# Last chunk of the DLRM tower handled tile by tile: separate scratch, reused SBUF and full-fp32 MLP operands

A Trainium2 kernel in raw Bass, reviewed for correctness before it was run.

## The reference

~~~python
import numpy as np
import jax
import jax.numpy as jnp
def _softmax(x, axis=-1):
    return jax.nn.softmax(x, axis=axis)
def _gelu(x):
    return jax.nn.gelu(x, approximate=True)
def _silu(x):
    return jax.nn.silu(x)
def _sigmoid(x):
    return jax.nn.sigmoid(x)
def _layernorm(x, axis=-1, eps=1e-05):
    m = jnp.mean(x, axis=axis, keepdims=True)
    v = jnp.var(x, axis=axis, keepdims=True)
    return (x - m) / jnp.sqrt(v + eps)
def _scatter_add(tgt, idx, src, axis=0):
    return tgt.at[idx].add(src)
def _segment_sum(src, seg, n):
    return jax.ops.segment_sum(src, seg, n)
kernel_name = 'mk_dlrm_tower_d1_rec_r8_109305'
def setup_inputs(seed: int=0):
    np.random.seed(seed)
    _w = jnp.asarray
    def _rec_inputs():
        import jax
        import jax.numpy as jnp
        _tk = jax.random.key(seed)
        ids = jnp.stack([jax.random.randint(jax.random.fold_in(_tk, 200 + f), (2048,), 0, v, jnp.int32) for f, v in enumerate([1250, 1250, 12500, 12500, 12500, 12500, 1250, 1250, 1000, 1000, 1000, 125000, 1250, 1000, 1250, 1250, 12500, 12500, 1250, 1000, 12500, 1000, 12500, 1250, 1250, 1250])], axis=1)
        tbl_0 = 0.05 * jax.random.normal(jax.random.fold_in(_tk, 500 + 0), (1250, 128), jnp.float32)
        tbl_1 = 0.05 * jax.random.normal(jax.random.fold_in(_tk, 500 + 1), (1250, 128), jnp.float32)
        tbl_2 = 0.05 * jax.random.normal(jax.random.fold_in(_tk, 500 + 2), (12500, 128), jnp.float32)
        tbl_3 = 0.05 * jax.random.normal(jax.random.fold_in(_tk, 500 + 3), (12500, 128), jnp.float32)
        tbl_4 = 0.05 * jax.random.normal(jax.random.fold_in(_tk, 500 + 4), (12500, 128), jnp.float32)
        tbl_5 = 0.05 * jax.random.normal(jax.random.fold_in(_tk, 500 + 5), (12500, 128), jnp.float32)
        tbl_6 = 0.05 * jax.random.normal(jax.random.fold_in(_tk, 500 + 6), (1250, 128), jnp.float32)
        tbl_7 = 0.05 * jax.random.normal(jax.random.fold_in(_tk, 500 + 7), (1250, 128), jnp.float32)
        tbl_8 = 0.05 * jax.random.normal(jax.random.fold_in(_tk, 500 + 8), (1000, 128), jnp.float32)
        tbl_9 = 0.05 * jax.random.normal(jax.random.fold_in(_tk, 500 + 9), (1000, 128), jnp.float32)
        tbl_10 = 0.05 * jax.random.normal(jax.random.fold_in(_tk, 500 + 10), (1000, 128), jnp.float32)
        tbl_11 = 0.05 * jax.random.normal(jax.random.fold_in(_tk, 500 + 11), (125000, 128), jnp.float32)
        tbl_12 = 0.05 * jax.random.normal(jax.random.fold_in(_tk, 500 + 12), (1250, 128), jnp.float32)
        tbl_13 = 0.05 * jax.random.normal(jax.random.fold_in(_tk, 500 + 13), (1000, 128), jnp.float32)
        tbl_14 = 0.05 * jax.random.normal(jax.random.fold_in(_tk, 500 + 14), (1250, 128), jnp.float32)
        tbl_15 = 0.05 * jax.random.normal(jax.random.fold_in(_tk, 500 + 15), (1250, 128), jnp.float32)
        tbl_16 = 0.05 * jax.random.normal(jax.random.fold_in(_tk, 500 + 16), (12500, 128), jnp.float32)
        tbl_17 = 0.05 * jax.random.normal(jax.random.fold_in(_tk, 500 + 17), (12500, 128), jnp.float32)
        tbl_18 = 0.05 * jax.random.normal(jax.random.fold_in(_tk, 500 + 18), (1250, 128), jnp.float32)
        tbl_19 = 0.05 * jax.random.normal(jax.random.fold_in(_tk, 500 + 19), (1000, 128), jnp.float32)
        tbl_20 = 0.05 * jax.random.normal(jax.random.fold_in(_tk, 500 + 20), (12500, 128), jnp.float32)
        tbl_21 = 0.05 * jax.random.normal(jax.random.fold_in(_tk, 500 + 21), (1000, 128), jnp.float32)
        tbl_22 = 0.05 * jax.random.normal(jax.random.fold_in(_tk, 500 + 22), (12500, 128), jnp.float32)
        tbl_23 = 0.05 * jax.random.normal(jax.random.fold_in(_tk, 500 + 23), (1250, 128), jnp.float32)
        tbl_24 = 0.05 * jax.random.normal(jax.random.fold_in(_tk, 500 + 24), (1250, 128), jnp.float32)
        tbl_25 = 0.05 * jax.random.normal(jax.random.fold_in(_tk, 500 + 25), (1250, 128), jnp.float32)
        _rk = jax.random.fold_in(_tk, 7)
        r_dense_features = -0.000520686 + 1.00062 * jax.random.normal(jax.random.fold_in(_rk, 101), (2048, 128), jnp.float32)
        W_top1 = 0.0405887 * jax.random.normal(jax.random.fold_in(_tk, 801), (607, 512), jnp.float32)
        W_top2 = 0.0441942 * jax.random.normal(jax.random.fold_in(_tk, 802), (512, 256), jnp.float32)
        W_top3 = 0.0625 * jax.random.normal(jax.random.fold_in(_tk, 803), (256, 1), jnp.float32)
        b_top1 = jnp.zeros((512,), jnp.float32)
        b_top2 = jnp.zeros((256,), jnp.float32)
        return (r_dense_features, ids, tbl_0, tbl_1, tbl_2, tbl_3, tbl_4, tbl_5, tbl_6, tbl_7, tbl_8, tbl_9, tbl_10, tbl_11, tbl_12, tbl_13, tbl_14, tbl_15, tbl_16, tbl_17, tbl_18, tbl_19, tbl_20, tbl_21, tbl_22, tbl_23, tbl_24, tbl_25, W_top1, b_top1, W_top2, b_top2, W_top3)
    r_dense_features, ids, tbl_0, tbl_1, tbl_2, tbl_3, tbl_4, tbl_5, tbl_6, tbl_7, tbl_8, tbl_9, tbl_10, tbl_11, tbl_12, tbl_13, tbl_14, tbl_15, tbl_16, tbl_17, tbl_18, tbl_19, tbl_20, tbl_21, tbl_22, tbl_23, tbl_24, tbl_25, W_top1, b_top1, W_top2, b_top2, W_top3 = _rec_inputs()
    def _L0_rec_setup():
        import jax, jax.numpy as jnp
        import numpy as np
        F = 26
        B, D = (2048, 128)
        _IU0, _IU1 = np.triu_indices(F + 1, k=1)
        _IU0 = jnp.asarray(_IU0)
        _IU1 = jnp.asarray(_IU1)
        key = jax.random.key(seed)
        k1, k2 = jax.random.split(key)
        dense_features = jax.random.normal(k1, (B, D), dtype=jnp.float32)
        sparse_features = jax.random.normal(k2, (B, F, D), dtype=jnp.float32)
        return {'dense_features': dense_features, 'sparse_features': sparse_features}
    _L0_rec_all = _L0_rec_setup()
    _L0_rec_in = {k: v for k, v in _L0_rec_all.items() if k in ()}
    del _L0_rec_all
    return {'r_dense_features': r_dense_features, 'ids': ids, 'tbl_0': tbl_0, 'tbl_1': tbl_1, 'tbl_2': tbl_2, 'tbl_3': tbl_3, 'tbl_4': tbl_4, 'tbl_5': tbl_5, 'tbl_6': tbl_6, 'tbl_7': tbl_7, 'tbl_8': tbl_8, 'tbl_9': tbl_9, 'tbl_10': tbl_10, 'tbl_11': tbl_11, 'tbl_12': tbl_12, 'tbl_13': tbl_13, 'tbl_14': tbl_14, 'tbl_15': tbl_15, 'tbl_16': tbl_16, 'tbl_17': tbl_17, 'tbl_18': tbl_18, 'tbl_19': tbl_19, 'tbl_20': tbl_20, 'tbl_21': tbl_21, 'tbl_22': tbl_22, 'tbl_23': tbl_23, 'tbl_24': tbl_24, 'tbl_25': tbl_25, 'W_top1': W_top1, 'b_top1': b_top1, 'W_top2': W_top2, 'b_top2': b_top2, 'W_top3': W_top3}
def reference(r_dense_features, ids, tbl_0, tbl_1, tbl_2, tbl_3, tbl_4, tbl_5, tbl_6, tbl_7, tbl_8, tbl_9, tbl_10, tbl_11, tbl_12, tbl_13, tbl_14, tbl_15, tbl_16, tbl_17, tbl_18, tbl_19, tbl_20, tbl_21, tbl_22, tbl_23, tbl_24, tbl_25, W_top1, b_top1, W_top2, b_top2, W_top3):
    import jax
    import jax.numpy as jnp
    def _L0_rec_ref(dense_features, sparse_features):
        import jax, jax.numpy as jnp
        import numpy as np
        F = 26
        B, D = (2048, 128)
        _IU0, _IU1 = np.triu_indices(F + 1, k=1)
        _IU0 = jnp.asarray(_IU0)
        _IU1 = jnp.asarray(_IU1)
        combined = jnp.concatenate([dense_features[:, None, :], sparse_features], axis=1)
        interactions = jnp.einsum('bfd,bgd->bfg', combined, combined)
        interactions_flat = interactions[:, _IU0, _IU1]
        return jnp.concatenate([dense_features, interactions_flat], axis=1)
    e = jnp.stack([tbl_0[ids[:, 0]], tbl_1[ids[:, 1]], tbl_2[ids[:, 2]], tbl_3[ids[:, 3]], tbl_4[ids[:, 4]], tbl_5[ids[:, 5]], tbl_6[ids[:, 6]], tbl_7[ids[:, 7]], tbl_8[ids[:, 8]], tbl_9[ids[:, 9]], tbl_10[ids[:, 10]], tbl_11[ids[:, 11]], tbl_12[ids[:, 12]], tbl_13[ids[:, 13]], tbl_14[ids[:, 14]], tbl_15[ids[:, 15]], tbl_16[ids[:, 16]], tbl_17[ids[:, 17]], tbl_18[ids[:, 18]], tbl_19[ids[:, 19]], tbl_20[ids[:, 20]], tbl_21[ids[:, 21]], tbl_22[ids[:, 22]], tbl_23[ids[:, 23]], tbl_24[ids[:, 24]], tbl_25[ids[:, 25]]], axis=1)
    z = _L0_rec_ref(r_dense_features, e)
    z = z.reshape(z.shape[0], -1)
    h = jnp.concatenate([z, r_dense_features], axis=1)
    h = jnp.maximum(h @ W_top1 + b_top1, 0.0)
    h = jnp.maximum(h @ W_top2 + b_top2, 0.0)
    y = h @ W_top3
    return y
_drawn_inputs = setup_inputs
def setup_inputs(seed=0):
    import zlib
    import numpy as np
    out = dict(_drawn_inputs(seed))
    spreads = {'b_top1': (0.0, 0.1), 'b_top2': (0.0, 0.1)}
    factors = {}
    for name, (base, spread) in spreads.items():
        noise = np.random.default_rng([zlib.crc32(name.encode()), seed]).standard_normal(out[name].shape)
        drawn = base * np.exp(spread * noise) if base else spread * noise
        out[name] = jnp.asarray(drawn.astype(out[name].dtype))
    for name, factor in factors.items():
        out[name] = (out[name] * factor).astype(out[name].dtype)
    return out
~~~

## The kernel before

This version passed the check below.

~~~python
import numpy as np
import concourse.bass as bass
from concourse import mybir
from contextlib import ExitStack
F32 = mybir.dt.float32
F32R = mybir.dt.float32r
I32 = mybir.dt.int32
ACT = mybir.ActivationFunctionType
ALU = mybir.AluOpType
BATCH, DIM, TABLES = 2048, 128, 26
FEATURES = TABLES + 1
HID1, HID2 = 512, 256
PAIRS = FEATURES * (FEATURES - 1) // 2
P = 128
TILE, CHUNK_TILES, LAP_TILES = P, 2, 4
TILES = BATCH // TILE
CHUNK = TILE * CHUNK_TILES
CHUNKS = BATCH // CHUNK
LAPS = TILES // LAP_TILES
MEMBERS, GROUPS = 4, TILE // 4
CHUNK_GROUPS = GROUPS * CHUNK_TILES
GROUP_COLS = MEMBERS * FEATURES
BATCH_GROUPS = 4
GRAM_BATCHES = GROUPS // BATCH_GROUPS
PART_ROWS = 125
TURNS = [([8, 9], 8), ([10, 13], 8), ([19, 21], 8), ([0], 10)]
PICKED = [f for of_turn, _ in TURNS for f in of_turn]
PARTS_OF = {f: parts for of_turn, parts in TURNS for f in of_turn}
GATHERED = [f for f in range(TABLES) if f not in PICKED]
PLACE = {f: 1 + n for n, f in enumerate(GATHERED + PICKED)}
UNIT = 4
UNITS = [GATHERED[n:n + UNIT] for n in range(0, len(GATHERED), UNIT)]
NU = len(UNITS)
NT = len(TURNS)
MOST = max(len(of_turn) for of_turn, _ in TURNS)
PICK_ITEMS = [(turn, part) for turn, (_, parts) in enumerate(TURNS) for part in range(parts)]
PICKS = len(PICK_ITEMS)
PICK_END = [sum(parts for _, parts in TURNS[:turn + 1]) for turn in range(NT)]
PART_KINDS = sorted(set(PARTS_OF.values()))
RING = 3
PART_AT = {f: sum(PARTS_OF[g] for g in PICKED[:n]) for n, f in enumerate(PICKED)}
ALL_PARTS = sum(PARTS_OF[f] for f in PICKED)
SHIFTS = (FEATURES - 1) // 2
PAIR_TILES = 3
PAIR_F = FEATURES // PAIR_TILES
PAIR_ROWS = SHIFTS * PAIR_F
WRAP_F = FEATURES - SHIFTS
H1_TILES, H2_TILES = HID1 // P, HID2 // P
ACCS = H1_TILES + H2_TILES + 1
LAST_K = [PAIR_TILES] * H1_TILES + [H1_TILES - 1] * H2_TILES + [H2_TILES - 1]
MLP_ITEMS = [(acc, k) for acc in range(ACCS) for k in range(LAST_K[acc] + 1)]
SHIFTED = 24
FIRST_CUTS = dict(pick=[0, 7, 14, 21, 28, PICKS])
SECOND_CUTS = dict(gram=[0, 4, 8, 8, 8, GRAM_BATCHES], pick=[0, 4, 11, 18, 26, PICKS])
LATER_CUTS = [dict(gram=[0, 1, 3, 4, 6, GRAM_BATCHES], mlp=[0, 5, 10, 15, 20, SHIFTED]),
              dict(gram=[0, 0, 0, 2, 5, GRAM_BATCHES], pick=[0, 6, 13, 20, 27, PICKS],
                   mlp=[SHIFTED] + [len(MLP_ITEMS)] * 5),
              dict(gram=[0, 1, 3, 4, 6, GRAM_BATCHES], mlp=[0, 5, 10, 15, 20, len(MLP_ITEMS)]),
              dict(gram=[0, 0, 0, 2, 5, GRAM_BATCHES], pick=[0, 6, 13, 20, 27, PICKS])]
LAST_CUTS = dict(gram=[0, 0, 2, 6, 8, GRAM_BATCHES])
def merge(*lists):
    keyed = [((n + 0.5) / len(x), i, v) for i, x in enumerate(lists) for n, v in enumerate(x)]
    return [v for _, _, v in sorted(keyed, key=lambda k: k[:2])]
def events(t, j, u):
    cuts = (FIRST_CUTS if t == 0 else SECOND_CUTS if t == 1 else LAST_CUTS if t == TILES - 1
            else LATER_CUTS[j])
    items = dict(gram=range(GRAM_BATCHES), pick=range(PICKS), mlp=MLP_ITEMS)
    return [("unit", u)] + merge(*([(kind, n) for n in items[kind][at[u]:at[u + 1]]] for kind, at in cuts.items()))
def steps(emit, lap, tiles):
    for j in tiles:
        t = LAP_TILES * lap + j if isinstance(lap, int) else None
        for u in range(NU):
            for kind, which in events(t, j, u):
                if kind != "mlp" or t != 2:
                    emit(kind, which, lap, j)
def gram_tile(lap, j):
    return (lap, j - 1) if j else (lap - 1, LAP_TILES - 1)
def mlp_chunk(lap, j):
    return 2 * lap + j // 2 - 2
def pick_chunk(lap, j):
    return 2 * lap + (j + 1) // 2, (j + 1) // 2 % 2
def build(nc, ids, picked_ids, x_t, tables, w_pairs, w_dense_a, w_dense_b, b1, w2, b2, w3, eye, row_of, out):
    ids_t = ids.rearrange("(t p) f -> t p f", p=P)
    picked_ids_c = picked_ids.rearrange("n (c m) -> c n m", m=CHUNK)
    x_tiles = x_t.rearrange("d (t p) -> t d p", p=TILE)
    x_chunks = x_t.rearrange("d (c n) -> c d n", n=CHUNK)
    out_v = out.rearrange("(c j s q) o -> c o s j q", j=CHUNK_TILES, s=MEMBERS, q=GROUPS)
    scratch = nc.dram_tensor("gram_scratch", [2, FEATURES + SHIFTS, FEATURES, MEMBERS, CHUNK_GROUPS], F32).ap()
    with ExitStack() as ctx:
        def sb(name, shape, dt=F32):
            return ctx.enter_context(nc.sbuf_tensor(name, shape, dt))
        def pb(name):
            return ctx.enter_context(nc.psum_tensor(name, [P, 512], F32))
        def sem(name):
            return ctx.enter_context(nc.semaphore(name))
        index = sb("index", [P, LAP_TILES, TABLES], I32)
        rows = sb("rows", [P, 2, len(GATHERED), DIM])
        x_tile = sb("x_tile", [P, 2, TILE])
        emb = sb("emb", [P, LAP_TILES, GROUPS, MEMBERS, FEATURES])
        halves = sb("halves", [PART_ROWS, 2, ALL_PARTS * DIM], F32R)
        row_sb = sb("row_sb", [PART_ROWS, len(PART_KINDS), max(PART_KINDS)])
        picked_ids_sb = sb("picked_ids_sb", [PART_ROWS, len(PICKED), CHUNK], I32)
        one_hot = sb("one_hot", [PART_ROWS, RING, MOST * CHUNK], F32R)
        gram = sb("gram", [GROUP_COLS, GROUP_COLS, CHUNK_GROUPS])
        pairs = sb("pairs", [PAIR_ROWS, PAIR_TILES, MEMBERS, CHUNK_GROUPS])
        x_mlp = sb("x_mlp", [P, CHUNK])
        pair_halves = sb("pair_halves", [PAIR_ROWS, 2, PAIR_TILES, CHUNK], F32R)
        wp_halves = sb("wp_halves", [PAIR_ROWS, 2, PAIR_TILES, HID1], F32R)
        wx_sb = sb("wx_sb", [P, HID1])
        w2_sb = sb("w2_sb", [P, H1_TILES, HID2])
        w3_sb = sb("w3_sb", [P, H2_TILES])
        b1_sb = sb("b1_sb", [P, H1_TILES])
        b2_sb = sb("b2_sb", [P, H2_TILES])
        eye_sb = sb("eye_sb", [P, P])
        h1 = sb("h1", [P, H1_TILES, CHUNK])
        h2 = sb("h2", [P, H2_TILES, CHUNK])
        y_row = h2[0:1, 0, :]
        spare = emb[:, 1:4].rearrange("p j q s f -> p (j q s f)")
        raw_tables = [spare[0:PART_ROWS, PART_AT[f] * DIM:(PART_AT[f] + PARTS_OF[f]) * DIM] for f in PICKED]
        wxb_sb = spare[:, ALL_PARTS * DIM:ALL_PARTS * DIM + HID1]
        wp_at = ALL_PARTS * DIM + HID1
        wp_sb = spare[0:PAIR_ROWS, wp_at:wp_at + PAIR_TILES * HID1].rearrange("r (k n) -> r k n", k=PAIR_TILES)
        unit_ps = [pb(f"unit_ps{i}") for i in range(2)]
        gram_ps = [pb(f"gram_ps{i}") for i in range(2)]
        mlp_ps = [pb(f"mlp_ps{i}") for i in range(2)]
        turn_ps = [pb(f"turn_ps{i}") for i in range(2)]
        index_in = [sem(f"index_in{i}") for i in range(LAP_TILES)]
        x_in = [sem(f"x_in{i}") for i in range(2)]
        picked_in = [sem(f"picked_in{i}") for i in range(NT)]
        gathered = [[sem(f"gathered{i}_{u}") for u in range(NU)] for i in range(2)]
        table_in = [sem(f"table_in{n}") for n in range(len(PICKED))]
        high_split, low_split = sem("high_split"), sem("low_split")
        weights_in, row_in, eye_in = sem("weights_in"), sem("row_in"), sem("eye_in")
        dense_summed = sem("dense_summed")
        x_placed = sem("x_placed")
        unit_ready, unit_taken = sem("unit_ready"), sem("unit_taken")
        one_hot_ready, one_hot_used, turn_taken = sem("one_hot_ready"), sem("one_hot_used"), sem("turn_taken")
        gram_ready, gram_taken = sem("gram_ready"), sem("gram_taken")
        scratch_out = sem("scratch_out")
        x_mlp_in, pairs_in = sem("x_mlp_in"), [sem(f"pairs_in{k}") for k in range(PAIR_TILES)]
        wp_split, pairs_high_split, pairs_split = sem("wp_split"), sem("pairs_high_split"), sem("pairs_split")
        mlp_ready = sem("mlp_ready")
        h1_taken, h2_taken, y_taken, y_out = sem("h1_taken"), sem("h2_taken"), sem("y_taken"), sem("y_out")
        gram_left = sem("gram_left")
        units_opened, loads_opened = sem("units_opened"), sem("loads_opened")
        WEIGHT_DMAS, SCRATCH_DMAS = 7, 2 * MEMBERS
        def emb_place(j, place, n):
            return emb[:, j, :, :, place:place + n].rearrange("d q s f -> d f s q")
        def number(lap, j):
            return LAP_TILES * lap + j
        def table_half(half, n):
            at = PART_AT[PICKED[n]] * DIM
            return halves[:, half, at:at + PARTS_OF[PICKED[n]] * DIM]
        def early(lap, j, tiles):
            return isinstance(lap, int) and number(lap, j) < tiles
        block = ctx.enter_context(nc.Block())
        @block.sync
        def _(sp):
            def load_index(lap, j):
                t = number(lap, j)
                if not early(lap, j, LAP_TILES):
                    sp.wait_ge(unit_ready, NU * (t - LAP_TILES + 1))
                    sp.sem_inc(loads_opened, 1)
                sp.dma_start(index[:, j, :], ids_t[t]).then_inc(index_in[j], 16)
            def load_x(lap, j):
                t = number(lap, j)
                if not early(lap, j, 2):
                    sp.wait_ge(x_placed, t - 1)
                    sp.sem_inc(loads_opened, 1)
                sp.dma_start(x_tile[:, j % 2, :], x_tiles[t]).then_inc(x_in[j % 2], 16)
            def load_picked_ids(c):
                if not (isinstance(c, int) and c == 0):
                    sp.wait_ge(one_hot_ready, PICKS * c)
                    sp.sem_inc(loads_opened, 1)
                for turn, (of_turn, _) in enumerate(TURNS):
                    n0 = PICKED.index(of_turn[0])
                    n1 = n0 + len(of_turn)
                    sp.dma_start(picked_ids_sb[:, n0:n1, :], picked_ids_c[c][n0:n1].unsqueeze(0).broadcast_to(
                        [PART_ROWS, n1 - n0, CHUNK])).then_inc(picked_in[turn], 16)
            def bounce(c, i):
                sp.wait_ge(gram_taken, GRAM_BATCHES * CHUNK_TILES * (c + 1))
                sp.sem_inc(loads_opened, 1)
                for s in range(MEMBERS):
                    r = FEATURES * s
                    own = gram[r:r + FEATURES, r:r + FEATURES, :]
                    wrapped = gram[r:r + SHIFTS, r + WRAP_F:r + FEATURES, :]
                    sp.dma_start(scratch[i, 0:FEATURES, :, s, :], own).then_inc(scratch_out, 16)
                    sp.dma_start(scratch[i, FEATURES:FEATURES + SHIFTS, WRAP_F:, s, :],
                                 wrapped).then_inc(scratch_out, 16)
                sp.wait_ge(h1_taken, H1_TILES * c + 1)
                sp.sem_inc(loads_opened, 1)
                sp.dma_start(x_mlp[:, :], x_chunks[c]).then_inc(x_mlp_in, 16)
                sp.wait_ge(scratch_out, 16 * SCRATCH_DMAS * (c + 1))
                sp.sem_inc(gram_left, 1)
                row = FEATURES * MEMBERS * CHUNK_GROUPS
                for k in range(PAIR_TILES):
                    first = scratch[i, 1 + PAIR_F * k, PAIR_F * k, 0, :]
                    src = bass.AP(tensor=first.tensor, offset=first.offset,
                                  ap=[[row, SHIFTS], [row + MEMBERS * CHUNK_GROUPS, PAIR_F],
                                      [1, MEMBERS * CHUNK_GROUPS]])
                    sp.dma_start(pairs[:, k].rearrange("r s g -> r (s g)"), src).then_inc(pairs_in[k], 16)
                for k in range(PAIR_TILES):
                    sp.wait_ge(pairs_in[k], 16 * (c + 1))
                sp.sem_inc(loads_opened, 1)
            load_index(0, 0)
            load_x(0, 0)
            load_picked_ids(0)
            for n, f in enumerate(PICKED):
                sp.dma_start(raw_tables[n], tables[f].rearrange("(p r) d -> p (r d)", r=PARTS_OF[f])
                             ).then_inc(table_in[n], 16)
                if n == 0:
                    sp.dma_start(eye_sb[:, :], eye).then_inc(eye_in, 16)
                    load_index(0, 1)
                    load_x(0, 1)
            load_index(0, 2)
            load_index(0, 3)
            load_picked_ids(1)
            load_x(0, 2)
            load_x(0, 3)
            with sp.Fori(1, LAPS) as lap:
                load_index(lap, 0)
                load_index(lap, 1)
                load_picked_ids(2 * lap)
                bounce(2 * lap - 2, 0)
                load_x(lap, 0)
                load_x(lap, 1)
                load_index(lap, 2)
                load_index(lap, 3)
                load_picked_ids(2 * lap + 1)
                bounce(2 * lap - 1, 1)
                load_x(lap, 2)
                load_x(lap, 3)
            bounce(CHUNKS - 2, 0)
            bounce(CHUNKS - 1, 1)
        @block.gpsimd
        def _(pool):
            def gather_tile(lap, j):
                i = j % 2
                pool.wait_ge(index_in[j], 16 * (lap + 1))
                pool.sem_inc(units_opened, 1)
                for u, unit in enumerate(UNITS):
                    if not early(lap, j, 2):
                        pool.wait_ge(unit_ready, NU * (number(lap, j) - 2) + u + 1)
                        pool.sem_inc(units_opened, 1)
                    for f in unit:
                        nc.gpsimd.indirect_dma_start(
                            out=rows[:, i, PLACE[f] - 1, :], out_offset=None, in_=tables[f],
                            in_offset=bass.IndirectOffsetOnAxis(ap=index[:, j, f:f + 1], axis=0),
                        ).then_inc(gathered[i][u], 16)
            for j in range(LAP_TILES):
                gather_tile(0, j)
            with pool.Fori(1, LAPS) as lap:
                for j in range(LAP_TILES):
                    gather_tile(lap, j)
        def mlp_operands(acc, k):
            if acc < H1_TILES:
                m = slice(acc * P, (acc + 1) * P)
                if k == 0:
                    return [(wx_sb[:, m], x_mlp[:, :].rearrange("d (j s q) -> d s j q", j=CHUNK_TILES, s=MEMBERS))]
                w_high, w_low = wp_halves[:, 0, k - 1, m], wp_halves[:, 1, k - 1, m]
                high, low = pair_halves[:, 0, k - 1, :], pair_halves[:, 1, k - 1, :]
                return [(w_high, high), (w_high, low), (w_low, high)]
            if acc < H1_TILES + H2_TILES:
                m = acc - H1_TILES
                return [(w2_sb[:, k, m * P:(m + 1) * P], h1[:, k, :])]
            return [(w3_sb[:, k:k + 1], h2[:, k, :])]
        @block.tensor
        def _(pe):
            def unit(lap, j, u):
                i, n = j % 2, NU * number(lap, j) + u
                pe.wait_ge(gathered[i][u], 16 * len(UNITS[u]) * (2 * lap + j // 2 + 1))
                if not (isinstance(lap, int) and n < 2):
                    pe.wait_ge(unit_taken, n - 1)
                for a, f in enumerate(UNITS[u]):
                    last = nc.tensor.transpose(unit_ps[(j + u) % 2][:, a * TILE:(a + 1) * TILE],
                                               rows[:, i, PLACE[f] - 1, :], eye_sb[:, :])
                last.then_inc(unit_ready, 1)
            def gram_batch(lap, j, b):
                if b == 0:
                    pe.wait_ge(unit_taken, NU * (number(lap, j) + 1))
                    pe.wait_ge(x_placed, number(lap, j) + 1)
                    pe.wait_ge(turn_taken, NT * (2 * lap + j // 2 + 1))
                n = GRAM_BATCHES * number(lap, j) + b
                if not (isinstance(lap, int) and n < 2):
                    pe.wait_ge(gram_taken, n - 1)
                for a in range(BATCH_GROUPS):
                    q = b * BATCH_GROUPS + a
                    group = emb[:, j, q, :, :].rearrange("d s f -> d (s f)")
                    last = nc.tensor.matmul(gram_ps[b % 2][0:GROUP_COLS, a * GROUP_COLS:(a + 1) * GROUP_COLS],
                                            group, group, start=True, stop=True)
                last.then_inc(gram_ready, 1)
            def pick(c, n):
                turn, part = PICK_ITEMS[n]
                of_turn, parts = TURNS[turn]
                if part == 0:
                    if isinstance(c, int) and c == 0:
                        pe.wait_ge(low_split, PICKED.index(of_turn[-1]) + 1)
                    if not (isinstance(c, int) and NT * c + turn < 2):
                        pe.wait_ge(turn_taken, NT * c + turn - 1)
                pe.wait_ge(one_hot_ready, PICKS * c + n + 1)
                for a, f in enumerate(of_turn):
                    at = (PART_AT[f] + part) * DIM
                    for half in range(2):
                        last = nc.tensor.matmul(
                            turn_ps[turn % 2][:, a * CHUNK:(a + 1) * CHUNK], halves[:, half, at:at + DIM],
                            one_hot[:, n % RING, a * CHUNK:(a + 1) * CHUNK],
                            start=(part == 0 and a == 0 and half == 0),
                            stop=(part == parts - 1 and a == len(of_turn) - 1 and half == 1),
                            skip_group_check=True)
                last.then_inc(one_hot_used, 1)
            def mlp_item(c, acc, k):
                if acc == 0 and k == 0:
                    pe.wait_ge(x_mlp_in, 16 * (c + 1))
                    pe.wait_ge(y_taken, c + 1)
                if acc == 0 and k > 0:
                    pe.wait_ge(pairs_split, PAIR_TILES * c + k)
                if acc == 1 and k == 0:
                    pe.wait_ge(h2_taken, H2_TILES * c + 1)
                if 2 <= acc < H1_TILES and k == 0:
                    pe.wait_ge(h1_taken, H1_TILES * c + acc)
                if acc == H1_TILES and k == 0:
                    pe.wait_ge(h1_taken, H1_TILES * (c + 1) + 1)
                if acc == ACCS - 1 and k == 0:
                    pe.wait_ge(h2_taken, H2_TILES * (c + 1) + 1)
                o = mlp_ps[acc % 2][0:(1 if acc == ACCS - 1 else P), 0:CHUNK]
                products = mlp_operands(acc, k)
                for n, (lhs, rhs) in enumerate(products):
                    last = nc.tensor.matmul(o, lhs, rhs, start=(k == 0 and n == 0),
                                            stop=(k == LAST_K[acc] and n == len(products) - 1))
                if k == LAST_K[acc]:
                    last.then_inc(mlp_ready, 1)
            def emit(kind, which, lap, j):
                if kind == "unit":
                    unit(lap, j, which)
                elif kind == "gram":
                    gram_batch(*gram_tile(lap, j), which)
                elif kind == "pick":
                    pick(pick_chunk(lap, j)[0], which)
                else:
                    mlp_item(mlp_chunk(lap, j), *which)
            pe.sem_inc(gram_ready, 1)
            pe.wait_ge(eye_in, 16)
            steps(emit, 0, range(3))
            pe.wait_ge(weights_in, 16 * WEIGHT_DMAS)
            pe.wait_ge(dense_summed, 1)
            pe.wait_ge(wp_split, 2)
            with pe.Fori(1, LAPS) as lap:
                steps(emit, lap - 1, [3])
                steps(emit, lap, range(3))
            steps(emit, LAPS - 1, [3])
            for b in range(GRAM_BATCHES):
                gram_batch(LAPS - 1, LAP_TILES - 1, b)
            for c in (CHUNKS - 2, CHUNKS - 1):
                for acc, k in MLP_ITEMS:
                    mlp_item(c, acc, k)
        @block.scalar
        def _(act):
            for started, n in ((h1_taken, 1), (h2_taken, 1), (y_taken, 1), (y_out, 16)):
                act.sem_inc(started, n)
            act.dma_start(row_sb[:], row_of).then_inc(row_in, 16)
            def place_x(lap, j):
                t = number(lap, j)
                if not early(lap, j, 3):
                    act.wait_ge(gram_ready, GRAM_BATCHES * (t - 3) + 1)
                act.wait_ge(x_in[j % 2], 16 * (2 * lap + j // 2 + 1))
                nc.scalar.copy(emb_place(j, 0, 1)[:, 0],
                               x_tile[:, j % 2, :].rearrange("d (s q) -> d s q", s=MEMBERS)).then_inc(x_placed, 1)
            def take_unit(lap, j, u):
                act.wait_ge(unit_ready, NU * number(lap, j) + u + 1)
                n = len(UNITS[u])
                src = unit_ps[(j + u) % 2][:, 0:n * TILE].rearrange("d (f s q) -> d f s q", f=n, s=MEMBERS)
                nc.scalar.copy(emb_place(j, PLACE[UNITS[u][0]], n), src).then_inc(unit_taken, 1)
            def take_batch(lap, j, b):
                if b == 0 and j % 2 == 0 and not early(lap, j, 2):
                    act.wait_ge(gram_left, 2 * lap + j // 2)
                act.wait_ge(gram_ready, GRAM_BATCHES * number(lap, j) + b + 2)
                g0 = (j % 2) * GROUPS + b * BATCH_GROUPS
                src = gram_ps[b % 2][0:GROUP_COLS, 0:BATCH_GROUPS * GROUP_COLS].rearrange(
                    "r (q n) -> r n q", q=BATCH_GROUPS)
                nc.scalar.copy(gram[:, :, g0:g0 + BATCH_GROUPS], src).then_inc(gram_taken, 1)
            def take_turn(c, i, turn):
                of_turn, _ = TURNS[turn]
                act.wait_ge(one_hot_used, PICKS * c + PICK_END[turn])
                if isinstance(c, int) and c == 0 and turn == 0:
                    act.wait_ge(low_split, len(PICKED))
                if isinstance(c, int) and c == 1 and turn == 0:
                    act.wait_ge(dense_summed, 1)
                    act.wait_ge(wp_split, 2)
                if not (isinstance(c, int) and c < 2):
                    act.wait_ge(gram_ready, GRAM_BATCHES * CHUNK_TILES * (c - 1) + 1)
                for a in range(CHUNK_TILES):
                    src = turn_ps[turn % 2][:, 0:len(of_turn) * CHUNK].rearrange(
                        "d (f j s q) -> d f j s q", f=len(of_turn), j=CHUNK_TILES, s=MEMBERS)[:, :, a]
                    last = nc.scalar.copy(emb_place(CHUNK_TILES * i + a, PLACE[of_turn[0]], len(of_turn)), src)
                last.then_inc(turn_taken, 1)
            def take_acc(c, acc):
                act.wait_ge(mlp_ready, ACCS * c + acc + 1)
                if acc < H1_TILES:
                    nc.scalar.activation(h1[:, acc, :], mlp_ps[acc % 2][:, 0:CHUNK], ACT.Relu,
                                         bias=b1_sb[:, acc:acc + 1]).then_inc(h1_taken, 1)
                elif acc < ACCS - 1:
                    m = acc - H1_TILES
                    if m == 0:
                        act.wait_ge(y_out, 16 * (c + 1))
                    nc.scalar.activation(h2[:, m, :], mlp_ps[acc % 2][:, 0:CHUNK], ACT.Relu,
                                         bias=b2_sb[:, m:m + 1]).then_inc(h2_taken, 1)
                else:
                    nc.scalar.copy(y_row, mlp_ps[acc % 2][0:1, 0:CHUNK]).then_inc(y_taken, 1)
                    act.wait_ge(y_taken, c + 2)
                    act.dma_start(out_v[c], y_row.rearrange("o (s j q) -> o s j q", s=MEMBERS,
                                                                  j=CHUNK_TILES)).then_inc(y_out, 16)
            def emit(kind, which, lap, j):
                if kind == "unit":
                    if which == 0:
                        place_x(lap, j)
                    take_unit(lap, j, which)
                elif kind == "gram":
                    take_batch(*gram_tile(lap, j), which)
                elif kind == "pick" and which + 1 in PICK_END:
                    take_turn(*pick_chunk(lap, j), PICK_END.index(which + 1))
                elif kind == "mlp" and which[1] == LAST_K[which[0]]:
                    take_acc(mlp_chunk(lap, j), which[0])
            for n in range(len(PICKED)):
                act.wait_ge(table_in[n], 16)
                nc.scalar.copy(table_half(0, n), raw_tables[n]).then_inc(high_split, 1)
            for dst, src in ((wp_sb, w_pairs), (wx_sb[:], w_dense_a), (wxb_sb, w_dense_b), (w2_sb[:], w2),
                             (w3_sb[:], w3), (b1_sb[:], b1), (b2_sb[:], b2)):
                act.dma_start(dst, src).then_inc(weights_in, 16)
            steps(emit, 0, range(3))
            act.wait_ge(weights_in, 16 * WEIGHT_DMAS)
            with act.Fori(1, LAPS) as lap:
                steps(emit, lap - 1, [3])
                steps(emit, lap, range(3))
            steps(emit, LAPS - 1, [3])
            for b in range(GRAM_BATCHES):
                take_batch(LAPS - 1, LAP_TILES - 1, b)
            for c in (CHUNKS - 2, CHUNKS - 1):
                for acc in range(ACCS):
                    take_acc(c, acc)
            act.wait_ge(y_out, 16 * (CHUNKS + 1))
        @block.vector
        def _(dve):
            def build_one_hots(c, picks=range(PICKS)):
                for n in picks:
                    turn, part = PICK_ITEMS[n]
                    of_turn, parts = TURNS[turn]
                    if part == 0:
                        dve.wait_ge(picked_in[turn], 16 * (c + 1))
                    if n >= RING:
                        dve.wait_ge(one_hot_used, PICKS * c + n + 1 - RING)
                    elif not (isinstance(c, int) and c == 0):
                        dve.wait_ge(one_hot_used, PICKS * (c - 1) + max(range(n, PICKS, RING)) + 1)
                    n0 = PICKED.index(of_turn[0])
                    n1 = n0 + len(of_turn)
                    kind = PART_KINDS.index(parts)
                    nc.vector.tensor_scalar(
                        one_hot[:, n % RING, 0:(n1 - n0) * CHUNK],
                        picked_ids_sb[:, n0:n1, :].rearrange("p a m -> p (a m)"),
                        row_sb[:, kind, part:part + 1], None, ALU.is_equal).then_inc(one_hot_ready, 1)
            def split_tables(start, end):
                for n in range(start, end):
                    dve.wait_ge(high_split, n + 1)
                    nc.vector.tensor_tensor(table_half(1, n), raw_tables[n], table_half(0, n).bitcast(F32),
                                            ALU.subtract).then_inc(low_split, 1)
            def split_pairs(c):
                dve.wait_ge(h1_taken, H1_TILES * c + 1)
                for k in range(PAIR_TILES):
                    whole = pairs[:, k].rearrange("r s g -> r (s g)")
                    dve.wait_ge(pairs_in[k], 16 * (c + 1))
                    nc.vector.tensor_copy(pair_halves[:, 0, k, :], whole).then_inc(pairs_high_split, 1)
                    dve.wait_ge(pairs_high_split, PAIR_TILES * c + k + 1)
                    nc.vector.tensor_tensor(pair_halves[:, 1, k, :], whole, pair_halves[:, 0, k, :].bitcast(F32),
                                            ALU.subtract).then_inc(pairs_split, 1)
            dve.wait_ge(row_in, 16)
            build_one_hots(0, range(RING))
            split_tables(0, 2)
            build_one_hots(0, range(RING, PICK_END[0]))
            split_tables(2, 4)
            build_one_hots(0, range(PICK_END[0], PICK_END[1]))
            split_tables(4, len(PICKED))
            build_one_hots(0, range(PICK_END[1], PICKS))
            dve.wait_ge(weights_in, 16 * WEIGHT_DMAS)
            nc.vector.tensor_tensor(wx_sb[:, :], wx_sb[:, :], wxb_sb, ALU.add).then_inc(dense_summed, 1)
            nc.vector.tensor_copy(wp_halves[:, 0], wp_sb).then_inc(wp_split, 1)
            dve.wait_ge(wp_split, 1)
            nc.vector.tensor_tensor(wp_halves[:, 1], wp_sb, wp_halves[:, 0].bitcast(F32),
                                    ALU.subtract).then_inc(wp_split, 1)
            build_one_hots(1)
            with dve.Fori(2, CHUNKS) as c:
                build_one_hots(c)
                split_pairs(c - 2)
            split_pairs(CHUNKS - 2)
            split_pairs(CHUNKS - 1)
def pair_rows():
    feature_at = [0] + [1 + f for f in GATHERED + PICKED]
    index = {}
    for i in range(FEATURES):
        for j in range(i + 1, FEATURES):
            index[i, j] = len(index)
    found = np.zeros((PAIR_ROWS, PAIR_TILES), np.int64)
    for k in range(PAIR_TILES):
        for d in range(SHIFTS):
            for n in range(PAIR_F):
                f = PAIR_F * k + n
                a, b = feature_at[f], feature_at[(f + d + 1) % FEATURES]
                found[d * PAIR_F + n, k] = index[min(a, b), max(a, b)]
    return found
def kernel(**inputs):
    import concourse.bacc as bacc
    from concourse.bass_utils import run_bass_kernel_spmd
    a = {k: np.ascontiguousarray(v) for k, v in inputs.items()}
    w1 = a["W_top1"]
    row_of = np.zeros((PART_ROWS, len(PART_KINDS), max(PART_KINDS)), np.float32)
    for kind, parts in enumerate(PART_KINDS):
        row_of[:, kind, :parts] = np.arange(PART_ROWS * parts).reshape(PART_ROWS, parts)
    arrays = {
        "ids": a["ids"],
        "picked_ids": np.ascontiguousarray(a["ids"][:, PICKED].T),
        "x_t": np.ascontiguousarray(a["r_dense_features"].T),
        "w_pairs": np.ascontiguousarray(w1[DIM:DIM + PAIRS][pair_rows()]),
        "w_dense_a": np.ascontiguousarray(w1[:DIM]),
        "w_dense_b": np.ascontiguousarray(w1[DIM + PAIRS:]),
        "b1": np.ascontiguousarray(a["b_top1"].reshape(H1_TILES, P).T),
        "w2": np.ascontiguousarray(a["W_top2"].reshape(H1_TILES, P, HID2).transpose(1, 0, 2)),
        "b2": np.ascontiguousarray(a["b_top2"].reshape(H2_TILES, P).T),
        "w3": np.ascontiguousarray(a["W_top3"].reshape(H2_TILES, P).T),
        "eye": np.eye(P, dtype=np.float32),
        "row_of": row_of,
    }
    for f in range(TABLES):
        arrays[f"tbl_{f}"] = a[f"tbl_{f}"]
    nc = bacc.Bacc("TRN2", target_bir_lowering=False, num_devices=1)
    ap = {k: nc.dram_tensor(k, v.shape, mybir.dt.from_np(v.dtype), kind="ExternalInput").ap()
          for k, v in arrays.items()}
    out = nc.dram_tensor("y", (BATCH, 1), F32, kind="ExternalOutput").ap()
    build(nc, ap["ids"], ap["picked_ids"], ap["x_t"], [ap[f"tbl_{f}"] for f in range(TABLES)], ap["w_pairs"], ap["w_dense_a"],
          ap["w_dense_b"], ap["b1"], ap["w2"], ap["b2"], ap["w3"], ap["eye"], ap["row_of"], out)
    r = run_bass_kernel_spmd(nc, [arrays], core_ids=[0])
    return r.results[0]["y"]
~~~

## The change

The change shortens the tail of the kernel. The last 256-row chunk is split into its two 128-row tiles, so the first tile's gram bounce and MLP can begin without waiting for the second tile's bounce. Their gram goes into the finished `emb` slots 0 and 1, and the pair weights and dense features are reloaded into the free `rows[:, 0]`. The tail MLP multiplies plain fp32 pairs, which removes the high/low split there, and chunk 6's MLP begins inside the last tile's step.

~~~diff
--- before.py
+++ after.py
@@ -48,17 +48,17 @@
 H1_TILES, H2_TILES = HID1 // P, HID2 // P
 ACCS = H1_TILES + H2_TILES + 1
 LAST_K = [PAIR_TILES] * H1_TILES + [H1_TILES - 1] * H2_TILES + [H2_TILES - 1]
 MLP_ITEMS = [(acc, k) for acc in range(ACCS) for k in range(LAST_K[acc] + 1)]
-SHIFTED = 24
+SHIFTED, BEGUN = 24, 4
 FIRST_CUTS = dict(pick=[0, 7, 14, 21, 28, PICKS])
 SECOND_CUTS = dict(gram=[0, 4, 8, 8, 8, GRAM_BATCHES], pick=[0, 4, 11, 18, 26, PICKS])
 LATER_CUTS = [dict(gram=[0, 1, 3, 4, 6, GRAM_BATCHES], mlp=[0, 5, 10, 15, 20, SHIFTED]),
               dict(gram=[0, 0, 0, 2, 5, GRAM_BATCHES], pick=[0, 6, 13, 20, 27, PICKS],
                    mlp=[SHIFTED] + [len(MLP_ITEMS)] * 5),
               dict(gram=[0, 1, 3, 4, 6, GRAM_BATCHES], mlp=[0, 5, 10, 15, 20, len(MLP_ITEMS)]),
               dict(gram=[0, 0, 0, 2, 5, GRAM_BATCHES], pick=[0, 6, 13, 20, 27, PICKS])]
-LAST_CUTS = dict(gram=[0, 0, 2, 6, 8, GRAM_BATCHES])
+LAST_CUTS = dict(gram=[0, 3, 6, 8, 8, GRAM_BATCHES], mlp=[0, 0, 0, 0, BEGUN, BEGUN])
 def merge(*lists):
     keyed = [((n + 0.5) / len(x), i, v) for i, x in enumerate(lists) for n, v in enumerate(x)]
     return [v for _, _, v in sorted(keyed, key=lambda k: k[:2])]
 def events(t, j, u):
@@ -75,18 +75,21 @@
                     emit(kind, which, lap, j)
 def gram_tile(lap, j):
     return (lap, j - 1) if j else (lap - 1, LAP_TILES - 1)
 def mlp_chunk(lap, j):
-    return 2 * lap + j // 2 - 2
+    return 2 * lap + (j + 1) // 2 - 2 if j == 3 else 2 * lap + j // 2 - 2
 def pick_chunk(lap, j):
     return 2 * lap + (j + 1) // 2, (j + 1) // 2 % 2
 def build(nc, ids, picked_ids, x_t, tables, w_pairs, w_dense_a, w_dense_b, b1, w2, b2, w3, eye, row_of, out):
     ids_t = ids.rearrange("(t p) f -> t p f", p=P)
     picked_ids_c = picked_ids.rearrange("n (c m) -> c n m", m=CHUNK)
     x_tiles = x_t.rearrange("d (t p) -> t d p", p=TILE)
     x_chunks = x_t.rearrange("d (c n) -> c d n", n=CHUNK)
     out_v = out.rearrange("(c j s q) o -> c o s j q", j=CHUNK_TILES, s=MEMBERS, q=GROUPS)
+    out_tiles = out.rearrange("(t p) o -> t o p", p=TILE)
     scratch = nc.dram_tensor("gram_scratch", [2, FEATURES + SHIFTS, FEATURES, MEMBERS, CHUNK_GROUPS], F32).ap()
+    last_scratch = nc.dram_tensor("last_scratch", [CHUNK_TILES, FEATURES + SHIFTS, FEATURES, MEMBERS, GROUPS],
+                                  F32).ap()
     with ExitStack() as ctx:
         def sb(name, shape, dt=F32):
             return ctx.enter_context(nc.sbuf_tensor(name, shape, dt))
         def pb(name):
@@ -119,8 +122,14 @@
         raw_tables = [spare[0:PART_ROWS, PART_AT[f] * DIM:(PART_AT[f] + PARTS_OF[f]) * DIM] for f in PICKED]
         wxb_sb = spare[:, ALL_PARTS * DIM:ALL_PARTS * DIM + HID1]
         wp_at = ALL_PARTS * DIM + HID1
         wp_sb = spare[0:PAIR_ROWS, wp_at:wp_at + PAIR_TILES * HID1].rearrange("r (k n) -> r k n", k=PAIR_TILES)
+        last_gram = [emb[0:GROUP_COLS, j].rearrange("r q s f -> r (q s f)").rearrange("r (n g) -> r n g", g=GROUPS)
+                     for j in range(CHUNK_TILES)]
+        rows_0 = rows[:, 0].rearrange("p n d -> p (n d)")
+        last_wp = rows_0[0:PAIR_ROWS, 0:PAIR_TILES * HID1].rearrange("r (k n) -> r k n", k=PAIR_TILES)
+        last_x = rows_0[:, PAIR_TILES * HID1:PAIR_TILES * HID1 + CHUNK]
+        last_pairs = pairs[:].rearrange("r k s g -> r k (s g)")
         unit_ps = [pb(f"unit_ps{i}") for i in range(2)]
         gram_ps = [pb(f"gram_ps{i}") for i in range(2)]
         mlp_ps = [pb(f"mlp_ps{i}") for i in range(2)]
         turn_ps = [pb(f"turn_ps{i}") for i in range(2)]
@@ -138,17 +147,19 @@
         gram_ready, gram_taken = sem("gram_ready"), sem("gram_taken")
         scratch_out = sem("scratch_out")
         x_mlp_in, pairs_in = sem("x_mlp_in"), [sem(f"pairs_in{k}") for k in range(PAIR_TILES)]
         wp_split, pairs_high_split, pairs_split = sem("wp_split"), sem("pairs_high_split"), sem("pairs_split")
-        mlp_ready = sem("mlp_ready")
+        mlp_ready, last_in = sem("mlp_ready"), sem("last_in")
         h1_taken, h2_taken, y_taken, y_out = sem("h1_taken"), sem("h2_taken"), sem("y_taken"), sem("y_out")
         gram_left = sem("gram_left")
         units_opened, loads_opened = sem("units_opened"), sem("loads_opened")
         WEIGHT_DMAS, SCRATCH_DMAS = 7, 2 * MEMBERS
         def emb_place(j, place, n):
             return emb[:, j, :, :, place:place + n].rearrange("d q s f -> d f s q")
         def number(lap, j):
             return LAP_TILES * lap + j
+        def width(tile):
+            return CHUNK if tile is None else TILE
         def table_half(half, n):
             at = PART_AT[PICKED[n]] * DIM
             return halves[:, half, at:at + PARTS_OF[PICKED[n]] * DIM]
         def early(lap, j, tiles):
@@ -201,8 +212,29 @@
                     sp.dma_start(pairs[:, k].rearrange("r s g -> r (s g)"), src).then_inc(pairs_in[k], 16)
                 for k in range(PAIR_TILES):
                     sp.wait_ge(pairs_in[k], 16 * (c + 1))
                 sp.sem_inc(loads_opened, 1)
+            def load_last():
+                sp.wait_ge(unit_ready, NU * (TILES - 1))
+                sp.dma_start(last_wp, w_pairs).then_inc(last_in, 16)
+                sp.dma_start(last_x, x_chunks[CHUNKS - 1]).then_inc(last_in, 16)
+            def bounce_tile(j):
+                sp.wait_ge(gram_taken, GRAM_BATCHES * (TILES - CHUNK_TILES + j + 1))
+                for s in range(MEMBERS):
+                    r = FEATURES * s
+                    own = last_gram[j][r:r + FEATURES, r:r + FEATURES, :]
+                    wrapped = last_gram[j][r:r + SHIFTS, r + WRAP_F:r + FEATURES, :]
+                    sp.dma_start(last_scratch[j, 0:FEATURES, :, s, :], own).then_inc(scratch_out, 16)
+                    sp.dma_start(last_scratch[j, FEATURES:FEATURES + SHIFTS, WRAP_F:, s, :],
+                                 wrapped).then_inc(scratch_out, 16)
+                sp.wait_ge(scratch_out, 16 * SCRATCH_DMAS * (CHUNKS + j))
+                sp.wait_ge(pairs_split, PAIR_TILES * (CHUNKS - 1))
+                row = FEATURES * TILE
+                for k in range(PAIR_TILES):
+                    first = last_scratch[j, 1 + PAIR_F * k, PAIR_F * k, 0, :]
+                    src = bass.AP(tensor=first.tensor, offset=first.offset,
+                                  ap=[[row, SHIFTS], [row + TILE, PAIR_F], [1, TILE]])
+                    sp.dma_start(last_pairs[:, k, j * TILE:(j + 1) * TILE], src).then_inc(pairs_in[k], 16)
             load_index(0, 0)
             load_x(0, 0)
             load_picked_ids(0)
             for n, f in enumerate(PICKED):
@@ -230,9 +262,11 @@
                 bounce(2 * lap - 1, 1)
                 load_x(lap, 2)
                 load_x(lap, 3)
             bounce(CHUNKS - 2, 0)
-            bounce(CHUNKS - 1, 1)
+            load_last()
+            for j in range(CHUNK_TILES):
+                bounce_tile(j)
         @block.gpsimd
         def _(pool):
             def gather_tile(lap, j):
                 i = j % 2
@@ -251,9 +285,12 @@
                 gather_tile(0, j)
             with pool.Fori(1, LAPS) as lap:
                 for j in range(LAP_TILES):
                     gather_tile(lap, j)
-        def mlp_operands(acc, k):
+        def mlp_operands(acc, k, tile):
+            if tile is not None and acc < H1_TILES:
+                m, n = slice(acc * P, (acc + 1) * P), slice(tile * TILE, (tile + 1) * TILE)
+                return [(wx_sb[:, m], last_x[:, n]) if k == 0 else (last_wp[:, k - 1, m], last_pairs[:, k - 1, n])]
             if acc < H1_TILES:
                 m = slice(acc * P, (acc + 1) * P)
                 if k == 0:
                     return [(wx_sb[:, m], x_mlp[:, :].rearrange("d (j s q) -> d s j q", j=CHUNK_TILES, s=MEMBERS))]
@@ -261,10 +298,10 @@
                 high, low = pair_halves[:, 0, k - 1, :], pair_halves[:, 1, k - 1, :]
                 return [(w_high, high), (w_high, low), (w_low, high)]
             if acc < H1_TILES + H2_TILES:
                 m = acc - H1_TILES
-                return [(w2_sb[:, k, m * P:(m + 1) * P], h1[:, k, :])]
-            return [(w3_sb[:, k:k + 1], h2[:, k, :])]
+                return [(w2_sb[:, k, m * P:(m + 1) * P], h1[:, k, 0:width(tile)])]
+            return [(w3_sb[:, k:k + 1], h2[:, k, 0:width(tile)])]
         @block.tensor
         def _(pe):
             def unit(lap, j, u):
                 i, n = j % 2, NU * number(lap, j) + u
@@ -307,24 +344,29 @@
                             start=(part == 0 and a == 0 and half == 0),
                             stop=(part == parts - 1 and a == len(of_turn) - 1 and half == 1),
                             skip_group_check=True)
                 last.then_inc(one_hot_used, 1)
-            def mlp_item(c, acc, k):
+            def mlp_item(c, acc, k, tile=None):
                 if acc == 0 and k == 0:
-                    pe.wait_ge(x_mlp_in, 16 * (c + 1))
+                    if tile is None:
+                        pe.wait_ge(x_mlp_in, 16 * (c + 1))
+                    elif tile == 0:
+                        pe.wait_ge(last_in, 32)
                     pe.wait_ge(y_taken, c + 1)
-                if acc == 0 and k > 0:
+                if acc == 0 and k > 0 and tile is None:
                     pe.wait_ge(pairs_split, PAIR_TILES * c + k)
+                if acc == 0 and k > 0 and tile is not None:
+                    pe.wait_ge(pairs_in[k - 1], 16 * (c + 1))
                 if acc == 1 and k == 0:
                     pe.wait_ge(h2_taken, H2_TILES * c + 1)
                 if 2 <= acc < H1_TILES and k == 0:
                     pe.wait_ge(h1_taken, H1_TILES * c + acc)
                 if acc == H1_TILES and k == 0:
                     pe.wait_ge(h1_taken, H1_TILES * (c + 1) + 1)
                 if acc == ACCS - 1 and k == 0:
                     pe.wait_ge(h2_taken, H2_TILES * (c + 1) + 1)
-                o = mlp_ps[acc % 2][0:(1 if acc == ACCS - 1 else P), 0:CHUNK]
-                products = mlp_operands(acc, k)
+                o = mlp_ps[acc % 2][0:(1 if acc == ACCS - 1 else P), 0:width(tile)]
+                products = mlp_operands(acc, k, tile)
                 for n, (lhs, rhs) in enumerate(products):
                     last = nc.tensor.matmul(o, lhs, rhs, start=(k == 0 and n == 0),
                                             stop=(k == LAST_K[acc] and n == len(products) - 1))
                 if k == LAST_K[acc]:
@@ -349,11 +391,13 @@
                 steps(emit, lap, range(3))
             steps(emit, LAPS - 1, [3])
             for b in range(GRAM_BATCHES):
                 gram_batch(LAPS - 1, LAP_TILES - 1, b)
-            for c in (CHUNKS - 2, CHUNKS - 1):
+            for acc, k in MLP_ITEMS[BEGUN:]:
+                mlp_item(CHUNKS - 2, acc, k)
+            for tile in range(CHUNK_TILES):
                 for acc, k in MLP_ITEMS:
-                    mlp_item(c, acc, k)
+                    mlp_item(CHUNKS - 1 + tile, acc, k, tile)
         @block.scalar
         def _(act):
             for started, n in ((h1_taken, 1), (h2_taken, 1), (y_taken, 1), (y_out, 16)):
                 act.sem_inc(started, n)
@@ -370,15 +414,16 @@
                 n = len(UNITS[u])
                 src = unit_ps[(j + u) % 2][:, 0:n * TILE].rearrange("d (f s q) -> d f s q", f=n, s=MEMBERS)
                 nc.scalar.copy(emb_place(j, PLACE[UNITS[u][0]], n), src).then_inc(unit_taken, 1)
             def take_batch(lap, j, b):
-                if b == 0 and j % 2 == 0 and not early(lap, j, 2):
+                last = isinstance(lap, int) and number(lap, j) >= TILES - CHUNK_TILES
+                if b == 0 and j % 2 == 0 and not early(lap, j, 2) and not last:
                     act.wait_ge(gram_left, 2 * lap + j // 2)
                 act.wait_ge(gram_ready, GRAM_BATCHES * number(lap, j) + b + 2)
-                g0 = (j % 2) * GROUPS + b * BATCH_GROUPS
+                g0 = b * BATCH_GROUPS + (0 if last else (j % 2) * GROUPS)
                 src = gram_ps[b % 2][0:GROUP_COLS, 0:BATCH_GROUPS * GROUP_COLS].rearrange(
                     "r (q n) -> r n q", q=BATCH_GROUPS)
-                nc.scalar.copy(gram[:, :, g0:g0 + BATCH_GROUPS], src).then_inc(gram_taken, 1)
+                nc.scalar.copy((last_gram[j % 2] if last else gram)[:, :, g0:g0 + BATCH_GROUPS], src).then_inc(gram_taken, 1)
             def take_turn(c, i, turn):
                 of_turn, _ = TURNS[turn]
                 act.wait_ge(one_hot_used, PICKS * c + PICK_END[turn])
                 if isinstance(c, int) and c == 0 and turn == 0:
@@ -392,24 +437,27 @@
                     src = turn_ps[turn % 2][:, 0:len(of_turn) * CHUNK].rearrange(
                         "d (f j s q) -> d f j s q", f=len(of_turn), j=CHUNK_TILES, s=MEMBERS)[:, :, a]
                     last = nc.scalar.copy(emb_place(CHUNK_TILES * i + a, PLACE[of_turn[0]], len(of_turn)), src)
                 last.then_inc(turn_taken, 1)
-            def take_acc(c, acc):
+            def take_acc(c, acc, tile=None):
                 act.wait_ge(mlp_ready, ACCS * c + acc + 1)
                 if acc < H1_TILES:
-                    nc.scalar.activation(h1[:, acc, :], mlp_ps[acc % 2][:, 0:CHUNK], ACT.Relu,
+                    nc.scalar.activation(h1[:, acc, 0:width(tile)], mlp_ps[acc % 2][:, 0:width(tile)], ACT.Relu,
                                          bias=b1_sb[:, acc:acc + 1]).then_inc(h1_taken, 1)
                 elif acc < ACCS - 1:
                     m = acc - H1_TILES
                     if m == 0:
                         act.wait_ge(y_out, 16 * (c + 1))
-                    nc.scalar.activation(h2[:, m, :], mlp_ps[acc % 2][:, 0:CHUNK], ACT.Relu,
+                    nc.scalar.activation(h2[:, m, 0:width(tile)], mlp_ps[acc % 2][:, 0:width(tile)], ACT.Relu,
                                          bias=b2_sb[:, m:m + 1]).then_inc(h2_taken, 1)
                 else:
-                    nc.scalar.copy(y_row, mlp_ps[acc % 2][0:1, 0:CHUNK]).then_inc(y_taken, 1)
+                    nc.scalar.copy(y_row[:, 0:width(tile)], mlp_ps[acc % 2][0:1, 0:width(tile)]).then_inc(y_taken, 1)
                     act.wait_ge(y_taken, c + 2)
-                    act.dma_start(out_v[c], y_row.rearrange("o (s j q) -> o s j q", s=MEMBERS,
-                                                                  j=CHUNK_TILES)).then_inc(y_out, 16)
+                    if tile is None:
+                        act.dma_start(out_v[c], y_row.rearrange("o (s j q) -> o s j q", s=MEMBERS,
+                                                                j=CHUNK_TILES)).then_inc(y_out, 16)
+                    else:
+                        act.dma_start(out_tiles[TILES - CHUNK_TILES + tile], y_row[:, 0:TILE]).then_inc(y_out, 16)
             def emit(kind, which, lap, j):
                 if kind == "unit":
                     if which == 0:
                         place_x(lap, j)
@@ -433,12 +481,15 @@
                 steps(emit, lap, range(3))
             steps(emit, LAPS - 1, [3])
             for b in range(GRAM_BATCHES):
                 take_batch(LAPS - 1, LAP_TILES - 1, b)
-            for c in (CHUNKS - 2, CHUNKS - 1):
+            for acc, k in MLP_ITEMS[BEGUN:]:
+                if k == LAST_K[acc]:
+                    take_acc(CHUNKS - 2, acc)
+            for tile in range(CHUNK_TILES):
                 for acc in range(ACCS):
-                    take_acc(c, acc)
-            act.wait_ge(y_out, 16 * (CHUNKS + 1))
+                    take_acc(CHUNKS - 1 + tile, acc, tile)
+            act.wait_ge(y_out, 16 * (CHUNKS + 2))
         @block.vector
         def _(dve):
             def build_one_hots(c, picks=range(PICKS)):
                 for n in picks:
@@ -489,9 +540,8 @@
             with dve.Fori(2, CHUNKS) as c:
                 build_one_hots(c)
                 split_pairs(c - 2)
             split_pairs(CHUNKS - 2)
-            split_pairs(CHUNKS - 1)
 def pair_rows():
     feature_at = [0] + [1 + f for f in GATHERED + PICKED]
     index = {}
     for i in range(FEATURES):
~~~

## The check

The check is the build for the chip, then a run in the instruction-level simulator with its race detector on. The run must end, and the outputs must be finite and agree with the reference within bounds. The ways it can end:

A. it passes
B. a data race: two accesses to the same memory (SBUF, PSUM or DRAM) that nothing orders, a PSUM bank conflict among them
C. a semaphore race: a wait that different increments can meet, or an increment or clear that is not ordered with a wait and can change what the wait sees
D. deadlock or hang: instructions wait on each other for ever, whether the build finds the cycle, the simulator stops, or the run times out
E. NaN or inf turns up in an output or on the way
F. wrong values: finite, but they differ from the reference by more than the check allows
G. a read of memory that was never written or still holds another tile's data, or an access out of bounds
H. the build refuses the kernel: no space, an operand or instruction that the hardware rules do not allow, or a check of the builder such as low-precision accumulation
I. the chip stops the program with an error

## The review, before the run

**Schedule.** `mlp_chunk(3, 3)` is 6 + 2 - 2 = 6, the chunk meant. `LAST_CUTS` emits items 0..3 at u=3, so the scalar engine takes acc 0 there. `MLP_ITEMS[BEGUN:]` gives both engines acc 1..6. Inside the loops t is None for j=3 and no MLP item is emitted, so only the peeled tile 15 changes.

**Counts, with c = 7 and 8 for the two tiles.**
- `y_taken` reaches 1+7 = 8, then 9. `h2_taken` reaches 15 and 17. `mlp_ready` advances by 7 per pass. All match the waits.
- `y_out` ends at 16 + 9*16 = 160 = `16 * (CHUNKS + 2)`.
- `scratch_out` is 896 after chunk 6, then 1024 and 1152, as `16 * SCRATCH_DMAS * (CHUNKS + j)` asks.
- `gram_taken` thresholds are 120 and 128.

No wait is short. Chunk 6's items wait on `bounce(6, 0)`, which needs only tile 13's gram and chunk 5's h1, so no cycle forms.

**`emb` slots 0 and 1 as `last_gram`.** The scalar engine overwrites them after `gram_ready` reaches 8*14+2 = 114 or more, so the gram matmuls of tiles 12 and 13 are finished. No pick of a further chunk is emitted at t=15. The view is 108 x 108 x 32, that is 108 x 32 = 3456 floats per partition, exactly the slot's row, and eight batches write all of it.

**`rows[:, 0]`.** `load_last` waits for `NU * (TILES - 1)` = 75, so tile 14's transposes are done; tile 15 uses `rows[:, 1]`. The weights take 1536 floats and x takes 256, out of 2432. PE waits for all 32 of `last_in`. The older sync code puts a `sem_inc(loads_opened, 1)` after its waits and the new code does not. The new waits are static and nothing reads that semaphore, so this looks harmless.

**Layouts.** `last_scratch` has row 27*128 and diagonal step row + 128. The wrapped rows cover columns 14..26, so every gathered element is written. Flattening (s, q) gives natural batch order, which agrees with `last_x` and `out_tiles`. Output width is 128 throughout.

**Numerics.** Full fp32 products replace three float32r products; no loss.

**`pairs`.** Overwriting chunk 6's pairs waits for `pairs_split` at 21, after the vector engine's last read. Tiles 0 and 1 fill disjoint columns, so the data regions do not collide.

**`pairs_in`, the least trusted place.** Each `pairs_in[k]` stands at 112 after chunk 6. `bounce_tile(0)` adds 16 and `bounce_tile(1)` adds 16 to the same semaphore. PE's tile-0 wait is `pe.wait_ge(pairs_in[k - 1], 16 * (c + 1))` = 128, which lies between the two.

Something must therefore finish the first DMA before the second is issued. Between them, sync waits on `gram_taken` 128, `scratch_out` 1152 and `pairs_split` 21. The first comes from tile 15's gram, emitted before the tail MLP. The second counts only scratch stores, and the third is already met. None of them follows `pairs_in`.

The old `bounce` closed with `sp.wait_ge(pairs_in[k], 16 * (c + 1))` for every k; `bounce_tile` has no such line. The Trainium skill's DMA page says DMAs from one issuing engine do not complete in FIFO order. It also says two in flight on one semaphore can satisfy a wait meant for the first. So tile 1's increments could meet tile 0's wait.

Elsewhere the kernel keeps one semaphore per outstanding load (`table_in[n]`, `picked_in[turn]`, `index_in[j]`) or waits for the total. This is the only exception found. In practice the first DMA will be long finished, so values should be right; the question is whether the detector treats the two increments as unordered.

Chances: A 0.33, B 0.07, C 0.53, D 0.02, E 0.005, F 0.015, G 0.01, H 0.015, I 0.005.
Forecast: C

## The result

The version failed with a semaphore race.

~~~text
SemaphoreRace: PE (I-2687) waits for semaphore $143 pairs_in0 >= 128, which can be met by SP (I-327) (incremented it to 128) and also by SP (I-341) (incremented it to 144): on hardware the wait may pass after either.
~~~

## The repair

A later version passed the same check. Against the failing version:

~~~diff
--- before.py
+++ after.py
@@ -228,6 +228,9 @@
                                  wrapped).then_inc(scratch_out, 16)
                 sp.wait_ge(scratch_out, 16 * SCRATCH_DMAS * (CHUNKS + j))
                 sp.wait_ge(pairs_split, PAIR_TILES * (CHUNKS - 1))
+                if j == 1:
+                    for k in range(PAIR_TILES):
+                        sp.wait_ge(pairs_in[k], 16 * CHUNKS)
                 row = FEATURES * TILE
                 for k in range(PAIR_TILES):
                     first = last_scratch[j, 1 + PAIR_F * k, PAIR_F * k, 0, :]
~~~

## Why

**The fault.** Both tiles of the last chunk load `last_pairs` through the same three semaphores, and no wait of SP on those semaphores stands between the first tile's loads and the second tile's. The line is `sp.dma_start(last_pairs[:, k, j * TILE:(j + 1) * TILE], src).then_inc(pairs_in[k], 16)` in `bounce_tile`. The affected wait is `pe.wait_ge(pairs_in[k - 1], 16 * (c + 1))` in `mlp_item`.

**The arithmetic.** Chunks 0 to 6 each add 16 to `pairs_in[0]`, so it stands at 112. `bounce_tile(0)` takes it to 128 and `bounce_tile(1)` to 144. For tile 0 the tail MLP runs with c = 7, so PE waits for 16 * 8 = 128. That is the threshold in the message; tile 1 would wait for 144.

**The two increments.** The SP instruction numbers fit this reading. After the k = 0 load of tile 0 come two more loads, the `gram_taken` wait, eight scratch stores, and the waits on `scratch_out` and `pairs_split`. That is 13 instructions, so the k = 0 load of tile 1 is the 14th after it, and 341 - 327 = 14.

**Why they are unordered.** After issuing tile 0's loads, SP waits on three things.
- `gram_taken` at 128 follows tile 15's gram batches, which PE issues before the tail MLP.
- `scratch_out` at 1152 is signalled only by scratch stores.
- `pairs_split` at 21 was already needed before tile 0's loads.

None of these is a wait on `pairs_in`. SP also never waits for PE to pass its wait at 128. As far as waits on `pairs_in` show, both loads may be in flight when PE tests the count, and the count can reach 128 with help from either. The old `bounce` had no such gap: it closed with `sp.wait_ge(pairs_in[k], 16 * (c + 1))` for every k, and `bounce_tile` left that out. It also waited on `h1_taken` before its loads, which comes after the previous chunk's pairs were used; `bounce_tile` has no such wait between its two calls either.

**The repair.** For j == 1 it adds `sp.wait_ge(pairs_in[k], 16 * CHUNKS)` for every k, ahead of the loads. That is 16 * 8 = 128, so tile 1's loads are issued only after all three of tile 0's have fully completed. From then on 128 can mean only tile 0. This is a cure and not a silencing: the wait creates the missing order on the issuing engine. The message names only `pairs_in0`. The code treats `pairs_in1` and `pairs_in2` identically, and the repair covers all three.

One semaphore set per tile would also separate the increments (not run).

**What has nothing to do with it.**
- The repaired version passed with everything else in the change untouched: the reuse of `emb` and `rows[:, 0]`, the new cuts, the fp32 operands and the per-tile output.
- `sp.wait_ge(pairs_split, PAIR_TILES * (CHUNKS - 1))` protects chunk 6's pairs from being overwritten. It says nothing about the new loads.
- `last_in` also takes two DMAs, but PE waits for the total of 32, which only both together can reach.
- The old `bounce` follows its closing waits with `sp.sem_inc(loads_opened, 1)`. The repair adds none and passes, so it was not needed here.

**Not settled.** The run stopped on the semaphore check, so it does not show whether the failing version's values would have been right.

## On a chip

The hazard is real in kind: the Trainium skill's page "DMA: Bandwidth & Descriptors" says that with two DMAs in flight on one semaphore a wait can pass on the second one's partial increments, and PE would then multiply columns of `last_pairs` still holding chunk 6's pairs. Here eight scratch stores must complete between the two loads, and the same page says a semaphore increment lands only after earlier writes from its SDMA engine, so the early pass may be rare or even impossible. No chip run is shown, so whether it does harm is open.

## The review in hindsight

The review named the fault and chose the right letter. The deciding step was to list the three sync waits between the two loads and find that "None of them follows `pairs_in`". Comparing this with the closing wait of the old `bounce` then showed a wait that had been dropped. Its 128 is the threshold in the message, and its 112 plus two increments of 16 gives the message's 128 and 144.

One sentence was weaker: "In practice the first DMA will be long finished, so values should be right". No timing was shown for that, and a semaphore check is about order and not about likely arrival, as the rest of that sentence recognised. The old closing wait, placed before any later load on the same semaphores, already showed one way in which this kernel kept such loads apart, and `bounce_tile` put nothing in its place. That would have justified less than 0.33 for a pass.

## What to carry to other kernels

When a load is split into several DMAs on one semaphore, write down the running count and look for every wait whose threshold lies between two increments. For each, find the line that completes the earlier DMA before the later one is issued; a wait on another semaphore in between counts for this check where its increment follows some engine's wait for the earlier DMA, as `unit_ready` does for `index_in[j]`; the three waits here did not. If there is none, wait on the issuing engine first, wait only for the total, or give each DMA in flight its own semaphore. When a helper is copied and trimmed, check its closing waits first, since they may be what kept the next call apart.
